# A change to a kernel

A Trainium2 kernel in Tile for eight cores. Each change is traced through the code before it is run; then its result is given, and at the end why.

## The inputs

From the reference program:

~~~python
kernel_name = 'mk_adj_preln_d4_adj_r2_0ffb12'
~~~

The reference program's inputs, by name, type and shape, before any split over the cores:

~~~text
x: bfloat16 [8, 2048, 128]
adj: bfloat16 [2048, 2048]
L0_gnn_W: bfloat16 [128, 128]
L1_gnn_W: bfloat16 [128, 128]
L1_gnn_a: bfloat16 [256, 1]
L2_gnn_Wg0: bfloat16 [128, 128]
L2_gnn_bg0: bfloat16 [128]
L2_gnn_Wg1: bfloat16 [128, 128]
L2_gnn_bg1: bfloat16 [128]
L2_gnn_Wih: bfloat16 [4, 512, 128]
L2_gnn_Whh: bfloat16 [4, 512, 128]
L2_gnn_bih: bfloat16 [4, 512]
L2_gnn_bhh: bfloat16 [4, 512]
L3_gnn_W1: bfloat16 [256, 128]
L3_gnn_b1: bfloat16 [256]
L3_gnn_g1: bfloat16 [256]
L3_gnn_be1: bfloat16 [256]
L3_gnn_W2: bfloat16 [128, 256]
L3_gnn_b2: bfloat16 [128]
L3_gnn_g2: bfloat16 [128]
L3_gnn_be2: bfloat16 [128]
~~~

## The kernel

This version passes the check below.

~~~python
import concourse.bass as bass
from concourse import masks, mybir
from concourse.libnrt import PhysicalAddress, get_dma_mask_from_physical, logical_to_physical_core_id
BF = mybir.dt.bfloat16
F32 = mybir.dt.float32
ALU = mybir.AluOpType
ACT = mybir.ActivationFunctionType
AX = mybir.AxisListType.X
GRP = [list(range(8))]
EPS = 1e-5
def input_shard_spec():
    return {"x": (("core_a", "core_b", "hbm"), None, None)}
def kernel(tc, ins, outs):
    nc = tc.nc
    V, S_, G_, PE, SY = nc.vector, nc.scalar, nc.gpsimd, nc.tensor, nc.sync
    out = outs[0]
    adj = ins["adj"]
    pid = nc.sync.partition_id()
    with (
        tc.sbuf_pool(name="const", bufs=1) as C,
        tc.sbuf_pool(name="work", bufs=1) as W,
        tc.psum_pool(name="ps", bufs=1) as PS,
    ):
        E1 = tc.sbuf_pool(name="early", bufs=1)
        X = E1.__enter__()
        class Ring:
            def __init__(self, banks):
                self.b, self.i = banks, 0
            def __call__(self, shape, dt, name="rb"):
                k = self.b[self.i % len(self.b)]
                self.i += 1
                return PS.tile(shape, dt, name=name, tag=f"b{k}")
        def bank(i, shape=(128, 512), dt=F32, name="bk"):
            return PS.tile(list(shape), dt, name=name, tag=f"b{i}")
        idn = C.tile([128, 128], BF, name="idn")
        masks.make_identity(nc, idn[:])
        ones = C.tile([128, 128], BF, name="ones")
        V.memset(ones[:], 1.0)
        zeros = C.tile([128, 512], BF, name="zeros")
        V.memset(zeros[:], 0.0)
        mhalf = C.tile([128, 16], F32, name="mhalf")
        V.memset(mhalf[:], -0.5)
        def zstart(ps_ap):
            PE.matmul(ps_ap, lhsT=zeros[:, 0:128], rhs=zeros[:, 0:ps_ap.shape[-1]], start=True, stop=False, skip_group_check=True)
        def after(a, b):
            tc.add_manual_dep(a.ins, b.ins.name, mybir.DependencyInfo(mybir.DependencyClass.NoSync, mybir.DependencyReason.DATA), reason="issue order")
        def throttle(a, b):
            tc.add_manual_dep(a.ins, b.ins.name, mybir.DependencyInfo(mybir.DependencyClass.Sync, mybir.DependencyReason.DATA), reason="few loads in flight")
        SM = X.tile([128, 16, 2048], BF, name="SM")
        AT = C.tile([128, 16, 2048], BF, name="AT")
        xin = X.tile([128, 16, 129], BF, name="xin", tag="xin")
        off = pid * 256
        asl, acol = [], []
        for t in range(2):
            a = X.tile([128, 2048], BF, name=f"asl{t}", tag="pt", bufs=2)
            SY.dma_start(out=a[:], in_=adj[bass.ds(off + t * 128, 128), :])
            asl.append(a)
        for t in range(2):
            a = X.tile([128, 8, 256], BF, name=f"acol{t}", tag="ptp", bufs=2)
            SY.dma_start(out=a[:], in_=adj[t * 1024:(t + 1) * 1024, bass.ds(off, 256)].rearrange("(t p) m -> p t m", p=128))
            acol.append(a)
        w0 = C.tile([128, 128], BF, name="w0")
        w1e = C.tile([128, 130], BF, name="w1e")
        wg0 = C.tile([128, 128], BF, name="wg0")
        wg1 = C.tile([128, 128], BF, name="wg1")
        l3w1 = W.tile([128, 2, 128], BF, name="l3w1")
        l3w2 = W.tile([128, 2, 128], BF, name="l3w2")
        rows = W.tile([64, 128], BF, name="rows")
        V.memset(rows[:], 0.0)
        bgr = C.tile([1, 2, 128], BF, name="bgr")
        bg0b = C.tile([128, 128], BF, name="bg0b")
        dgb = C.tile([128, 16, 1], BF, name="dgb")
        rowlist = [("L1_gnn_a", 2), ("L2_gnn_bg0", 1), ("L2_gnn_bg1", 1), ("L3_gnn_g1", 2), ("L3_gnn_be1", 2),
                   ("L3_gnn_g2", 1), ("L3_gnn_be2", 1), ("L2_gnn_bih", 16), ("L2_gnn_bhh", 16)]
        rpos, r = {}, 0
        small = [(w1e[:, 0:128], ins["L1_gnn_W"][:, :])]
        for nm, n in rowlist:
            src = ins[nm]
            src = src.rearrange("a b -> (a b)") if len(src.shape) == 2 else src[:]
            small.append((rows[r:r + n, :], src.rearrange("(r c) -> r c", c=128)))
            rpos[nm] = r
            r += n
        small += [
            (l3w1[:], ins["L3_gnn_W1"].rearrange("(b q) d -> q b d", q=128)),
            (l3w2[:], ins["L3_gnn_W2"].rearrange("q (b h) -> q b h", b=2)),
            (wg0[:], ins["L2_gnn_Wg0"][:, :]), (wg1[:], ins["L2_gnn_Wg1"][:, :]),
            (bg0b[:], ins["L2_gnn_bg0"][:].unsqueeze(0).to_broadcast([128, 128])),
            (bgr[:, 1, :], ins["L2_gnn_bg1"][:].unsqueeze(0)),
            (dgb[:], bass.AP(adj.tensor if hasattr(adj, "tensor") else adj, 0, [[2049, 128], [2049 * 128, 16], [1, 1]]))]
        S_.dma_start(out=xin[:, :, 0:128], in_=ins["x"][0].rearrange("(t p) f -> p t f", p=128))
        S_.dma_start(out=w0[:], in_=ins["L0_gnn_W"][:, :])
        fly = []
        for k in range(16):
            d = SY.dma_start(out=SM[:, k, :], in_=adj[k * 128:(k + 1) * 128, :])
            if 3 <= k < 9:
                throttle(d, fly[k - 3])
            fly.append(d)
            if k >= 8:
                for d, s in small[(k - 8) * 2:(k - 8) * 2 + 2]:
                    SY.dma_start(out=d, in_=s)
        for d, s in small[16:]:
            SY.dma_start(out=d, in_=s)
        tp = Ring([4, 5, 6, 7])
        dpk = W.tile([128, 2, 4], F32, name="dpk")
        for t in range(2):
            rj = W.tile([128, 2048], BF, name="rj", tag="h")
            S_.activation(rj[:], asl[t][:], ACT.Copy, accum_out=dpk[:, t, 2:3])
        pcs = bank(0, [128, 2], name="pcs")
        for t in range(2):
            for j in range(16):
                PE.matmul(pcs[:, t:t + 1], lhsT=acol[j // 8][:, j % 8, t * 128:(t + 1) * 128], rhs=ones[:, 0:1], start=(j == 0), stop=(j == 15), skip_group_check=True)
        V.tensor_copy(dpk[:, :, 3], pcs[:])
        for t in range(2):
            for hf in range(2):
                p = tp([128, 1024], BF)
                for j in range(8):
                    PE.transpose(p[:, j * 128:(j + 1) * 128], acol[hf][:, j, t * 128:(t + 1) * 128], idn[:])
                ssl = W.tile([128, 1024], BF, name="ssl", tag="zc", bufs=3)
                V.tensor_tensor(ssl[:], p[:], asl[t][:, hf * 1024:(hf + 1) * 1024], ALU.add)
                S_.activation(ssl[:], ssl[:], ACT.Relu, accum_out=dpk[:, t, hf:hf + 1])
        ds = W.tile([128, 2], F32, name="ds")
        e0 = W.tile([128, 2], F32, name="e0")
        pk = W.tile([128, 2, 3], F32, name="pk")
        V.tensor_copy(pk[:, :, 1:3], dpk[:, :, 2:4])
        V.tensor_tensor(ds[:], dpk[:, :, 0], dpk[:, :, 1], ALU.add)
        V.tensor_scalar(e0[:], ds[:], 0.0, 2.0, ALU.is_equal, ALU.mult)
        V.scalar_tensor_tensor(ds[:], ds[:], 1.0, e0[:], ALU.mult, ALU.add)
        V.tensor_scalar(ds[:], ds[:], 0.5, None, ALU.mult)
        G_.tensor_tensor(pk[:, :, 0], ds[:], mhalf[:, 0:2], ALU.pow)
        dd = W.tile([128, 16, 3], F32, name="dd")
        with tc.collective(replica_groups=GRP, shared_outs=[dd[:]], sems=1) as cc:
            (recv,) = cc.sems
            n = cc.remote_dma_broadcast_einops(dd[:].rearrange("p (r t) k -> p r (t k)", r=8), pk[:].rearrange("p t k -> p (t k)"), remote_sem=recv, repeat="R p f -> S p R f")
            got_dd = cc.wait_inc(recv, n, acquire=[dd[:]])
        q = C.tile([128, 16], F32, name="q")
        iq = C.tile([128, 16], F32, name="iq")
        nhq = C.tile([128, 16], F32, name="nhq")
        V.tensor_copy(q[:], dd[:, :, 0])
        V.reciprocal(iq[:], q[:])
        V.tensor_scalar(nhq[:], q[:], -0.5, None, ALU.mult)
        xt = C.tile([128, 16, 128], F32, name="xt")
        def ln_stats(src, ts, rs=None):
            nt = len(ts)
            st = W.tile([128, 4, 6], F32, name="st", tag="st", bufs=2)
            mv = W.tile([128, 4, 2], F32, name="mv", tag="mv", bufs=4)
            if rs is None:
                rs = W.tile([128, 4], F32, name="rs", tag="rs", bufs=4)
            for u, t in enumerate(ts):
                V.bn_stats(st[:, u, :], src[:, t, :])
                V.bn_aggr(mv[:, u, :], st[:, u, :])
            V.tensor_scalar(rs[:, 0:nt], mv[:, 0:nt, 1], EPS, None, ALU.add)
            G_.tensor_tensor(rs[:, 0:nt], rs[:, 0:nt], mhalf[:, 0:nt], ALU.pow)
            return mv, rs
        def ln_nb(mv, rs, nt):
            nb = W.tile([128, 4], F32, name="nb", tag="nb", bufs=4)
            V.tensor_scalar(nb[:, 0:nt], mv[:, 0:nt, 0], -1.0, None, ALU.mult)
            G_.tensor_tensor(nb[:, 0:nt], nb[:, 0:nt], rs[:, 0:nt], ALU.mult)
            return nb
        C4 = [list(range(c * 4, c * 4 + 4)) for c in range(4)]
        h = W.tile([128, 16, 128], BF, name="h", tag="h")
        hw = W.tile([128, 16, 129], BF, name="hw", tag="hb")
        rs0 = W.tile([128, 16], F32, name="rs0")
        xb = Ring([1, 2, 3])
        for c in range(4):
            mv, rs = ln_stats(xin[:, :, 0:128], C4[c], rs0[:, c * 4:c * 4 + 4])
            p = xb([128, 512], BF)
            for u, t in enumerate(C4[c]):
                V.tensor_scalar(h[:, t, :], xin[:, t, 0:128], mv[:, u, 0:1], 0.0, ALU.subtract, ALU.max)
                PE.transpose(p[:, u * 128:(u + 1) * 128], h[:, t, :], idn[:])
            hT = W.tile([128, 512], BF, name="hT", tag="zc", bufs=3)
            V.tensor_copy(hT[:], p[:])
            p = xb([128, 4, 128], F32)
            for u, t in enumerate(C4[c]):
                PE.matmul(p[:, u, :], lhsT=hT[:, u * 128:(u + 1) * 128], rhs=w0[:], start=True, stop=True)
            S_.activation(hw[:, c * 4:c * 4 + 4, 0:128], p[:], ACT.Copy)
        hq = W.tile([128, 16, 128], BF, name="hq", tag="h")
        hd = X.tile([128, 16, 128], BF, name="hd", tag="Gr")
        V.tensor_tensor(nhq[:], nhq[:], rs0[:], ALU.mult)
        V.tensor_tensor(iq[:], iq[:], rs0[:], ALU.mult)
        for t in range(16):
            V.tensor_scalar(hq[:, t, :], hw[:, t, 0:128], nhq[:, t:t + 1], None, ALU.mult)
        acc = [bank(i, name="acc") for i in range(4)]
        for c in range(4):
            zstart(acc[c][:])
        def r3(ap):
            return ap.rearrange("p (j c) -> p j c", c=128)
        def mask_step(k):
            kc = slice(k * 128, (k + 1) * 128)
            V.tensor_scalar(SM[:, 0:k + 1, kc], AT[:, 0:k + 1, kc], 0.0, None, ALU.not_equal)
            if k:
                V.tensor_scalar(SM[:, k, 0:k * 128], AT[:, k, 0:k * 128], 0.0, None, ALU.not_equal)
        cols = C.tile([128, 64], F32, name="cols")
        colsb = C.tile([128, 2], BF, name="colsb")
        w1T = C.tile([128, 256], BF, name="w1T")
        w2T = C.tile([128, 2, 128], BF, name="w2T")
        wT = W.tile([128, 128], BF, name="wT")
        lb = C.tile([128, 16], F32, name="lb")
        wa1 = W.tile([128, 1], F32, name="wa1")
        wa1b = C.tile([128, 128], BF, name="wa1b")
        def weight_prep():
            p = tp([128, 1024], BF)
            for j in range(2):
                PE.transpose(p[:, j * 128:(j + 1) * 128], l3w1[:, j, :], idn[:])
                PE.transpose(p[:, 256 + j * 128:256 + (j + 1) * 128], l3w2[:, j, :], idn[:])
            PE.transpose(p[:, 512:640], w1e[:, 0:128], idn[:])
            PE.transpose(p[:, 640:704], rows[:], idn[0:64, 0:64])
            V.tensor_copy(wT[:], p[:, 512:640])
            V.tensor_copy(cols[:], p[:, 640:704])
            V.tensor_copy(colsb[:], p[:, 640:642])
            V.tensor_copy(w1T[:], p[:, 0:256])
            V.tensor_copy(w2T[:], p[:, 256:512].rearrange("p (b c) -> p b c", b=2))
            a0, a1 = rpos["L2_gnn_bih"], rpos["L2_gnn_bhh"]
            V.tensor_tensor(lb[:], cols[:, a0:a0 + 16], cols[:, a1:a1 + 16], ALU.add)
            p = tp([128, 2], F32)
            PE.matmul(p[:], lhsT=wT[:], rhs=colsb[:], start=True, stop=True)
            V.tensor_copy(w1e[:, 128:129], p[:, 1:2])
            V.tensor_copy(w1e[:, 129:130], p[:, 0:1])
            V.tensor_copy(wa1[:], p[:, 0:1])
            V.tensor_scalar(wa1b[:], ones[:], wa1[:, 0:1], None, ALU.mult)
        POOLK = (2, 3, 4, 5, 6, 7, 8, 9, 10, 11, 12, 13)
        def row_part(k):
            sv = SM[:, k, 0:k * 128]
            V.tensor_scalar(sv, sv, 0.0, None, ALU.max)
            for j in range(k):
                PE.matmul(acc[j // 4][:, (j % 4) * 128:(j % 4) * 128 + 128], lhsT=SM[:, k, j * 128:(j + 1) * 128], rhs=hq[:, k, :], start=False, stop=False, skip_group_check=True)
        for k in range(16):
            kc = slice(k * 128, (k + 1) * 128)
            for hf in range(2):
                p = tp([128, 1024], BF)
                for j in range(8):
                    jj = hf * 8 + j
                    PE.transpose(p[:, j * 128:(j + 1) * 128], SM[:, k, jj * 128:(jj + 1) * 128], idn[:])
                S_.activation(AT[:, hf * 8:hf * 8 + 8, kc], r3(p[:]), ACT.Copy)
                n = min(8, k + 1 - hf * 8)
                if n > 0:
                    sv = SM[:, hf * 8:hf * 8 + n, kc]
                    V.tensor_tensor(sv, r3(p[:, 0:n * 128]), sv, ALU.add)
                    V.tensor_scalar(sv, sv, 0.0, None, ALU.max)
            ak = acc[k // 4][:, (k % 4) * 128:(k % 4) * 128 + 128]
            if k:
                sv = SM[:, k, 0:k * 128]
                ti = (G_ if k in POOLK else V).tensor_tensor(sv, sv, AT[:, k, 0:k * 128], ALU.add)
                if k == POOLK[0]:
                    after(ti, got_dd)
            if k > 1:
                row_part(k - 1)
            for j in range(k + 1):
                PE.matmul(ak, lhsT=SM[:, j, kc], rhs=hq[:, j, :], start=False, stop=False, skip_group_check=True)
            if k == 15:
                row_part(15)
            if k >= 5:
                mask_step(k - 5)
            if 6 <= k < 10:
                c = k - 6
                for t in C4[c]:
                    S_.activation(hd[:, t, :], hw[:, t, 0:128], ACT.Copy, scale=iq[:, t:t + 1])
                PE.matmul(acc[c][:], lhsT=idn[:], rhs=hd[:, c * 4:c * 4 + 4, :], start=False, stop=False, skip_group_check=True)
            if k == 11:
                weight_prep()
        x2 = C.tile([128, 16, 128], F32, name="x2")
        h = W.tile([128, 16, 128], BF, name="h", tag="h")
        Gr = X.tile([128, 2048], BF, name="Gr", tag="Gr")
        JORD = [0, 1, 2, 3, 4, 5, 6, 7, 8, 9, 10, 11, 12, 13, 14, 15]
        ATILES = (1, 5, 9)
        PTILES = (2, 6, 10, 14)
        whf = X.tile([128, len(ATILES), 129], BF, name="whf")
        s12 = W.tile([128, 16, 2], F32, name="s12")
        E2 = W.tile([128, 16], F32, name="E2")
        T2 = W.tile([128, 16], F32, name="T2")
        NT2 = W.tile([128, 16], F32, name="NT2")
        F2 = W.tile([128, 16], F32, name="F2")
        tpb = Ring([4, 5, 6, 7])
        lnv = {}
        def stage_a(c):
            r0 = W.tile([128, 4, 128], BF, name="r0", tag="r0", bufs=2)
            for u in range(4):
                t = c * 4 + u
                S_.activation(r0[:, u, :], acc[c][:, u * 128:(u + 1) * 128], ACT.Relu, scale=q[:, t:t + 1])
            (V if c == 0 else G_).tensor_tensor(xt[:, c * 4:c * 4 + 4, :], xin[:, c * 4:c * 4 + 4, 0:128], r0[:], ALU.add)
            mv, rs = ln_stats(xt, C4[c])
            lnv[c] = (mv, rs, ln_nb(mv, rs, 4))
        def stage_b(c):
            mv, rs, nb = lnv[c]
            p = tpb([128, 512], BF)
            for u, t in enumerate(C4[c]):
                if u % 2:
                    V.tensor_scalar(h[:, t, :], xt[:, t, :], mv[:, u, 0:1], rs[:, u:u + 1], ALU.subtract, ALU.mult)
                else:
                    S_.activation(h[:, t, :], xt[:, t, :], ACT.Relu, scale=rs[:, u:u + 1], bias=nb[:, u:u + 1])
                PE.transpose(p[:, u * 128:(u + 1) * 128], h[:, t, :], idn[:])
            hT = W.tile([128, 512], BF, name="hT", tag="zc", bufs=3)
            V.tensor_scalar(hT[:], p[:], 0.0, None, ALU.max)
            p = tpb([128, 512], F32)
            PE.matmul(p[:], lhsT=wa1b[:], rhs=hT[:], start=True, stop=True)
            S_.activation(Gr[:, c * 512:(c + 1) * 512], p[:], ACT.Exp, scale=0.8)
            pw = []
            for v in range(2):
                p = tpb([128, 2, 256], F32)
                pw.append(p)
                cv = slice(c * 4 + v * 2, c * 4 + v * 2 + 2)
                for u in range(2):
                    w = v * 2 + u
                    PE.matmul(p[:, u, 0:130], lhsT=hT[:, w * 128:(w + 1) * 128], rhs=w1e[:], start=True, stop=True)
                S_.activation(E2[:, cv], p[:, :, 128], ACT.Exp)
                S_.activation(T2[:, cv], p[:, :, 128], ACT.Exp, scale=-0.8)
                S_.activation(F2[:, cv], p[:, :, 128], ACT.Exp, scale=0.2)
            c4 = slice(c * 4, c * 4 + 4)
            V.tensor_copy(whx[:, c4, 128], E2[:, c4])
            for v in range(2):
                t0 = c * 4 + v * 2
                V.tensor_tensor(whx[:, t0:t0 + 2, 0:128], pw[v][:, :, 0:128], E2[:, t0:t0 + 2].unsqueeze(2).to_broadcast([128, 2, 128]), ALU.mult)
                for u in range(2):
                    t = t0 + u
                    if t in ATILES:
                        i = ATILES.index(t)
                        S_.activation(whf[:, i, 0:128], pw[v][:, u, 0:128], ACT.Copy, scale=F2[:, t:t + 1])
                        V.tensor_copy(whf[:, i, 128:129], F2[:, t:t + 1])
                V.tensor_copy(s12[:, t0:t0 + 2, :], pw[v][:, :, 128:130])
            V.tensor_scalar(NT2[:, c4], T2[:, c4], -1.0, None, ALU.mult)
        stage_a(0)
        mask_step(11)
        stage_a(1)
        whx = W.tile([128, 16, 129], BF, name="whx", tag="hb")
        stage_b(0)
        stage_a(2)
        mask_step(12)
        stage_b(1)
        stage_a(3)
        mask_step(13)
        stage_b(2)
        mask_step(14)
        stage_b(3)
        mask_step(15)
        att = [bank(i, [128, 387], name="att") for i in range(6)]
        aview = [att[t // 3][:, (t % 3) * 129:(t % 3) * 129 + 129] for t in range(16)]
        for b in range(6):
            zstart(att[b][:])
        pts = {}
        def prep(j):
            kind = "a" if j in ATILES else "p" if j in PTILES else "d"
            pt = X.tile([128, 2048], BF, name="pt" + kind, tag={"a": "pta", "p": "ptp", "d": "pt"}[kind], bufs=2)
            if kind == "a":
                S_.activation(pt[:], Gr[:], ACT.Relu, bias=NT2[:, j:j + 1])
            else:
                V.tensor_scalar(pt[:], Gr[:], T2[:, j:j + 1], None, ALU.max)
            if kind == "p":
                G_.tensor_tensor(pt[:], pt[:], SM[:, j, :], ALU.mult)
            pts[j] = pt
        def finish_(j):
            pt = pts.pop(j)
            if j in ATILES:
                for t in range(16):
                    PE.matmul(aview[t], lhsT=SM[:, j, t * 128:(t + 1) * 128], rhs=whf[:, ATILES.index(j), :], start=False, stop=False, skip_group_check=True)
            if j not in PTILES:
                V.tensor_tensor(pt[:], pt[:], SM[:, j, :], ALU.mult)
            for t in range(16):
                PE.matmul(aview[t], lhsT=pt[:, t * 128:(t + 1) * 128], rhs=whx[:, j, :], start=False, stop=False, skip_group_check=True)
        order = [j for j in range(16)]
        early = [j for j in order if j in PTILES or j in ATILES]
        dts = [j for j in order if j not in early]
        prep(PTILES[0])
        prep(ATILES[0])
        done_p = done_a = 1
        for j in order:
            if j in dts:
                prep(j)
            if j in ATILES and done_a < len(ATILES):
                prep(ATILES[done_a])
                done_a += 1
            if j == PTILES[done_p - 1] - 1 and done_p < len(PTILES):
                prep(PTILES[done_p])
                done_p += 1
            finish_(j)
        dinv = C.tile([128, 16], F32, name="dinv")
        V.tensor_tensor(dinv[:], dd[:, :, 1], dd[:, :, 2], ALU.add)
        V.scalar_tensor_tensor(dinv[:], dinv[:], 1.0, dgb[:, :, 0], ALU.add, ALU.subtract)
        G_.tensor_tensor(dinv[:], dinv[:], mhalf[:], ALU.pow)
        rd = W.tile([128, 16], F32, name="rd")
        for b in range(6):
            n = min(3, 16 - b * 3)
            V.reciprocal(rd[:, b * 3:b * 3 + n], att[b][:].rearrange("p (t k) -> p t k", k=129)[:, 0:n, 128])
            for u in range(n):
                t = b * 3 + u
                if u == 2:
                    S_.activation(x2[:, t, :], aview[t][:, 0:128], ACT.Copy, scale=rd[:, t:t + 1])
                    G_.tensor_tensor(x2[:, t, :], x2[:, t, :], xt[:, t, :], ALU.add)
                else:
                    V.scalar_tensor_tensor(x2[:, t, :], aview[t][:, 0:128], rd[:, t:t + 1], xt[:, t, :], ALU.mult, ALU.add)
        E1.__exit__(None, None, None)
        E2_ = tc.sbuf_pool(name="late", bufs=1, reuse_waits="tile")
        L = E2_.__enter__()
        AB = [6, 7, 0, 1]
        rg = Ring([2, 3, 4, 5])
        rsb = W.tile([128, 16], BF, name="rsb")
        dinvb = W.tile([128, 16], BF, name="dinvb")
        rsB = L.tile([128, 2048], BF, name="rsB")
        dinvB = L.tile([128, 2048], BF, name="dinvB")
        V.tensor_copy(rsb[:], dd[:, :, 1])
        V.tensor_copy(dinvb[:], dinv[:])
        h = W.tile([128, 16, 128], BF, name="h", tag="h")
        for c in range(4):
            mv, rs = ln_stats(x2, C4[c])
            nb = ln_nb(mv, rs, 4)
            for u, t in enumerate(C4[c]):
                if u % 2:
                    V.tensor_scalar(h[:, t, :], x2[:, t, :], mv[:, u, 0:1], rs[:, u:u + 1], ALU.subtract, ALU.mult)
                    V.tensor_scalar(h[:, t, :], h[:, t, :], 0.0, None, ALU.max)
                else:
                    S_.activation(h[:, t, :], x2[:, t, :], ACT.Relu, scale=rs[:, u:u + 1], bias=nb[:, u:u + 1])
        wihT = L.tile([128, 2048], BF, name="wihT")
        whhT = L.tile([128, 2048], BF, name="whhT")
        wraw = []
        for nm in ("L2_gnn_Wih", "L2_gnn_Whh"):
            src = L.tile([128, 16, 128], BF, name="wraw", tag="wraw", bufs=2)
            SY.dma_start(out=src[:], in_=ins[nm].rearrange("p (g q) h -> q (p g) h", q=128))
            wraw.append(src)
        def lstm_w(i, hf):
            p = rg([128, 1024], BF)
            for j in range(8):
                PE.transpose(p[:, j * 128:(j + 1) * 128], wraw[i][:, hf * 8 + j, :], idn[:])
            S_.activation((wihT, whhT)[i][:, hf * 1024:(hf + 1) * 1024], p[:], ACT.Copy)
        def row_bc(dst, src, c, ring=rg):
            p = ring([128, 512], F32)
            for u in range(4):
                t = c * 4 + u
                PE.matmul(p[:, u * 128:(u + 1) * 128], lhsT=src[:, t:t + 1].to_broadcast([128, 128]), rhs=idn[:], start=True, stop=True)
            S_.activation(dst[:, c * 512:(c + 1) * 512], p[:], ACT.Copy)
        acc = [bank(i, name="acc") for i in AB]
        for m in range(16):
            for c in range(4):
                PE.matmul(acc[c][:], lhsT=h[:, m, :], rhs=AT[:, m, c * 512:(c + 1) * 512], start=(m == 0), stop=(m == 15))
            if 4 <= m < 8:
                row_bc(rsB, rsb, m - 4)
            if 8 <= m < 12:
                lstm_w((m - 8) // 2, m % 2)
            if m >= 12:
                row_bc(dinvB, dinvb, m - 12)
        h1 = W.tile([128, 16, 128], BF, name="h1", tag="hb")
        for c in range(4):
            ag = W.tile([128, 512], BF, name="ag", tag="zc" if c % 2 else "r0", bufs=2 + c % 2)
            (S_.activation(ag[:], acc[c][:], ACT.Copy) if c % 2 == 0 else V.tensor_copy(ag[:], acc[c][:]))
            p = rg([128, 4, 128], F32)
            c4 = slice(c * 4, c * 4 + 4)
            for u in range(4):
                t = c * 4 + u
                PE.matmul(p[:, u, :], lhsT=ag[:, u * 128:(u + 1) * 128], rhs=wg0[:], start=True, stop=(c % 2 == 0))
                if c % 2:
                    PE.matmul(p[:, u, :], lhsT=rsB[0:1, t * 128:(t + 1) * 128], rhs=bg0b[0:1, :], start=False, stop=True)
                else:
                    V.scalar_tensor_tensor(h1[:, t, :], bg0b[:], dd[:, t, 1:2], p[:, u, :], ALU.mult, ALU.add)
            if c % 2:
                S_.activation(h1[:, c4, :], p[:], ACT.Relu)
            else:
                V.tensor_scalar(h1[:, c4, :], h1[:, c4, :], 0.0, None, ALU.max)
        hl = L.tile([128, 2048], BF, name="hl")
        LB = [2, 4, 5, 4]
        lacc, lag = {}, {}
        def l2b_mm(c, m0, m1):
            if m0 == 0:
                lacc[c] = bank(LB[c], name="acc")
            for m in range(m0, m1):
                PE.matmul(lacc[c][:], lhsT=h1[:, m, :], rhs=AT[:, m, c * 512:(c + 1) * 512], start=(m == 0), stop=(m == 15))
            if m1 == 16:
                lag[c] = W.tile([128, 512], BF, name="ag", tag="zc", bufs=3)
                V.tensor_copy(lag[c][:], lacc[c][:])
        def l2b_fin(c):
            cs = slice(c * 512, (c + 1) * 512)
            p = bank(LB[c], name="pm")
            PE.matmul(p[:], lhsT=wg1[:], rhs=lag[c][:], start=True, stop=False)
            PE.matmul(p[:], lhsT=bgr[:, 1, :], rhs=rsB[0:1, cs], start=False, stop=True)
            V.tensor_scalar(hl[:, cs], p[:], 0.0, None, ALU.max)
        rings = [Ring([6, 7, 0]), Ring([1, 2, 3]), Ring([4, 5])]
        def chain(parts, ci):
            for pp, lo, hi in parts:
                nw = (hi - lo) // pp
                hv = hl[:, lo:lo + nw * pp].rearrange("p (w s) -> p w s", s=pp)
                cst = hprev = None
                pre = {}
                def xmm(gi, s):
                    p = rings[ci]([128, 512], F32, name="lp")
                    wsl = slice((pp - 1) * 512 + gi * 128, (pp - 1) * 512 + gi * 128 + 128)
                    PE.matmul(p[:, 0:nw], lhsT=wihT[:, wsl], rhs=hv[:, :, s], start=True, stop=(s == 0))
                    pre[gi] = (p, wsl)
                for s in range(pp):
                    g = {}
                    for gi in ((0, 2, 3) if s == 0 else (0, 2, 1, 3)):
                        if gi not in pre:
                            xmm(gi, s)
                        p, wsl = pre.pop(gi)
                        if s:
                            PE.matmul(p[:, 0:nw], lhsT=whhT[:, wsl], rhs=hprev[:, 0:nw], start=False, stop=True)
                        gt = L.tile([128, 512], BF, name=f"g{gi}", tag=f"g{gi}{ci}", bufs=2)
                        S_.activation(gt[:, 0:nw], p[:, 0:nw], ACT.Tanh if gi == 2 else ACT.Sigmoid,
                                      bias=lb[:, (pp - 1) * 4 + gi:(pp - 1) * 4 + gi + 1])
                        g[gi] = gt
                    cn = L.tile([128, 512], BF, name="cn", tag=f"cn{ci}", bufs=3)
                    V.tensor_tensor(cn[:, 0:nw], g[0][:, 0:nw], g[2][:, 0:nw], ALU.mult)
                    if s:
                        V.tensor_tensor(cst[:, 0:nw], cst[:, 0:nw], g[1][:, 0:nw], ALU.mult)
                        V.tensor_tensor(cn[:, 0:nw], cn[:, 0:nw], cst[:, 0:nw], ALU.add)
                    cst = cn
                    yield
                    th = L.tile([128, 512], BF, name="th", tag=f"th{ci}", bufs=2)
                    S_.activation(th[:, 0:nw], cn[:, 0:nw], ACT.Tanh)
                    if s == pp - 1:
                        V.tensor_tensor(hv[:, :, s], th[:, 0:nw], g[3][:, 0:nw], ALU.mult)
                    else:
                        hprev = L.tile([128, 512], BF, name="hp", tag=f"hp{ci}", bufs=2)
                        V.tensor_tensor(hprev[:, 0:nw], th[:, 0:nw], g[3][:, 0:nw], ALU.mult)
                        for gi in (0, 2, 1, 3)[:len(rings[ci].b)]:
                            xmm(gi, s + 1)
                    yield
        chains = [
            chain([(1, 0, 512), (1, 512, 768), (2, 0, 768), (3, 0, 768), (4, 0, 768)], 0),
            chain([(1, 768, 1024), (1, 1024, 1536), (2, 768, 1536), (3, 768, 1536), (4, 768, 1536)], 1),
            chain([(1, 1536, 2048), (2, 1536, 2048), (3, 1536, 2046), (4, 1536, 2048)], 2),
        ]
        phases = [22, 22, 20]
        def go(*cs):
            for c in cs:
                if phases[c]:
                    phases[c] -= 1
                    next(chains[c])
        h3 = W.tile([128, 16, 128], BF, name="h", tag="h")
        a3, lnx = {}, {}
        groups = [[0, 1, 2], [3, 4, 5], [6, 7, 8], [9, 10, 11], [12, 13], [14, 15]]
        xr = Ring([1])
        xe = Ring([1, 3])
        def x3a(gi):
            ts = groups[gi]
            nt = len(ts)
            p = (xr if gi < 4 else xe)([128, 512], BF)
            for u, t in enumerate(ts):
                PE.transpose(p[:, u * 128:(u + 1) * 128], hl[:, t * 128:(t + 1) * 128], idn[:])
            tsl = slice(ts[0], ts[-1] + 1)
            V.tensor_tensor(x2[:, tsl, :], x2[:, tsl, :], p[:, 0:nt * 128].rearrange("p (u f) -> p u f", f=128), ALU.add)
            mv, rs = ln_stats(x2, ts)
            G_.tensor_tensor(rs[:, 0:nt], rs[:, 0:nt], dinv[:, tsl], ALU.mult)
            lnx[gi] = (mv, rs, ln_nb(mv, rs, nt) if gi >= 4 else None)
        def x3h(gi):
            mv, rs, nb = lnx[gi]
            for u, t in enumerate(groups[gi]):
                if gi < 4 or u == 1:
                    V.tensor_scalar(h3[:, t, :], x2[:, t, :], mv[:, u, 0:1], rs[:, u:u + 1], ALU.subtract, ALU.mult)
                else:
                    S_.activation(h3[:, t, :], x2[:, t, :], ACT.Relu, scale=rs[:, u:u + 1], bias=nb[:, u:u + 1])
            for u, t in enumerate(groups[gi]):
                if gi < 4 or u == 1:
                    V.tensor_scalar(h3[:, t, :], h3[:, t, :], 0.0, None, ALU.max)
        def x3mm(ms, cl):
            for c in cl:
                if c not in a3:
                    a3[c] = bank((6, 7, 0, 2)[c], name="acc")
            for m in ms:
                for c in cl:
                    PE.matmul(a3[c][:], lhsT=h3[:, m, :], rhs=AT[:, m, c * 512:(c + 1) * 512], start=(m == 0), stop=False, skip_group_check=True)
        ET = mybir.EngineType
        with tc.manual_schedule(engines={ET.PE, ET.Activation, ET.DVE}):
            l2b_mm(0, 0, 16)
            l2b_mm(1, 0, 4)
            l2b_fin(0)
            l2b_mm(1, 4, 12)
            go(0)
            l2b_mm(1, 12, 16)
            l2b_mm(2, 0, 4)
            go(0)
            l2b_fin(1)
            l2b_mm(2, 4, 12)
            go(0, 1)
            l2b_mm(2, 12, 16)
            l2b_mm(3, 0, 4)
            go(0, 0, 1)
            l2b_fin(2)
            l2b_mm(3, 4, 10)
            go(1, 0)
            l2b_mm(3, 10, 16)
            go(0, 1, 1)
            go(0)
            l2b_fin(3)
            go(1, 0, 2)
            while phases[0]:
                go(1, 2, 0)
            rings[1] = Ring([2, 3])
            go(1)
            x3a(0)
            go(2)
            x3a(1)
            go(1, 2)
            x3h(0)
            go(1, 2)
            x3h(1)
            go(1)
            x3mm(groups[0], range(3))
            go(2, 1)
            x3mm(groups[1], range(3))
            while phases[1]:
                go(2, 1)
            go(2)
            x3a(2)
            go(2)
            x3a(3)
            go(2)
            x3h(2)
            go(2)
            x3h(3)
            go(2)
            x3mm(groups[2], range(3))
            go(2)
            x3mm(groups[3], range(3))
            while phases[2]:
                go(2)
            x3a(4)
            x3a(5)
            x3mm(range(12), [3])
            x3h(4)
            x3h(5)
        acc, h = a3, h3
        z = L.tile([128, 2, 2048], BF, name="z")
        st1 = W.tile([128, 2, 4, 6], F32, name="st1")
        for c in range(4):
            cs = slice(c * 512, (c + 1) * 512)
            for m in range(12, 16):
                PE.matmul(acc[c][:], lhsT=h[:, m, :], rhs=AT[:, m, cs], start=False, stop=False, skip_group_check=True)
            for u in range(4):
                PE.matmul(acc[c][:, u * 128:(u + 1) * 128], lhsT=h[:, c * 4 + u, :], rhs=idn[:], start=False, stop=True, skip_group_check=True)
            ag = W.tile([128, 512], BF, name="ag", tag="zc", bufs=3)
            V.tensor_tensor(ag[:], acc[c][:], dinvB[:, cs], ALU.mult)
            for b in range(2):
                p = rg([128, 512], F32)
                PE.matmul(p[:], lhsT=w1T[:, b * 128:(b + 1) * 128], rhs=ag[:], start=True, stop=True)
                V.bn_stats(st1[:, b, c, :], p[:])
                S_.activation(z[:, b, cs], p[:], ACT.Copy)
        x3b = W.tile([128, 16, 128], BF, name="x3b", tag="hb")
        x3T = L.tile([128, 2048], BF, name="x3T")
        for c in range(4):
            G_.tensor_copy(x3b[:, c * 4:c * 4 + 4, :], x2[:, c * 4:c * 4 + 4, :])
            p = rg([128, 512], BF)
            for u in range(4):
                PE.transpose(p[:, u * 128:(u + 1) * 128], x3b[:, c * 4 + u, :], idn[:])
            S_.activation(x3T[:, c * 512:(c + 1) * 512], p[:], ACT.Copy)
        def bn_scale(st, nb_, gname, bname, uid):
            ev = W.tile([128, 8, nb_ * 24], F32, name=f"ev{uid}")
            with tc.collective(replica_groups=GRP, shared_outs=[ev[:]], sems=1) as cc:
                (recv,) = cc.sems
                n = cc.remote_dma_broadcast_einops(ev[:], st[:].rearrange("p b c k -> p (b c k)"), remote_sem=recv, repeat="R p f -> S p R f")
                cc.wait_inc(recv, n, acquire=[ev[:]])
            m2 = W.tile([128, nb_, 2], F32, name=f"m2{uid}")
            e2 = W.tile([128, nb_, 192], F32, name=f"e2{uid}")
            sc = W.tile([128, nb_], F32, name=f"sc{uid}")
            bi = W.tile([128, nb_], F32, name=f"bi{uid}")
            for b in range(nb_):
                V.tensor_copy(e2[:, b, :].rearrange("p (r k) -> p r k", r=8), ev[:, :, b * 24:(b + 1) * 24])
                V.bn_aggr(m2[:, b, :], e2[:, b, :])
            V.tensor_scalar(sc[:], m2[:, :, 1], EPS, None, ALU.add)
            G_.tensor_tensor(sc[:], sc[:], mhalf[:, 0:nb_], ALU.pow)
            g0, b0 = rpos[gname], rpos[bname]
            V.tensor_tensor(sc[:], sc[:], cols[:, g0:g0 + nb_], ALU.mult)
            V.tensor_tensor(bi[:], m2[:, :, 0], sc[:], ALU.mult)
            V.tensor_tensor(bi[:], cols[:, b0:b0 + nb_], bi[:], ALU.subtract)
            return sc, bi
        sc1, bi1 = bn_scale(st1, 2, "L3_gnn_g1", "L3_gnn_be1", "a")
        hz = L.tile([128, 2, 2048], BF, name="hz")
        st2 = W.tile([128, 1, 4, 6], F32, name="st2")
        for c in range(4):
            cs = slice(c * 512, (c + 1) * 512)
            o2 = bank((6, 7, 0, 1)[c], name="o2")
            for b in range(2):
                if b == 0:
                    S_.activation(hz[:, b, cs], z[:, b, cs], ACT.Relu, scale=sc1[:, b:b + 1], bias=bi1[:, b:b + 1])
                else:
                    V.tensor_scalar(hz[:, b, cs], z[:, b, cs], sc1[:, b:b + 1], bi1[:, b:b + 1], ALU.mult, ALU.add)
                    V.tensor_scalar(hz[:, b, cs], hz[:, b, cs], 0.0, None, ALU.max)
                PE.matmul(o2[:], lhsT=w2T[:, b, :], rhs=hz[:, b, cs], start=(b == 0), stop=(b == 1))
            V.bn_stats(st2[:, 0, c, :], o2[:])
        ob = L.tile([128, 16, 128], BF, name="ob")
        x3v = x3T[:].rearrange("f (p t) -> f t p", t=16)
        hzv = hz[:].rearrange("f b (p t) -> f b t p", t=16)
        fin = [rg([128, 4, 128], F32, name="fin") for c in range(4)]
        for c in range(4):
            zstart(fin[c][:].rearrange("p u f -> p (u f)"))
            for u in range(4):
                PE.matmul(fin[c][:, u, :], lhsT=x3v[:, c * 4 + u, :], rhs=idn[:], start=False, stop=False, skip_group_check=True)
        sc2, bi2 = bn_scale(st2, 1, "L3_gnn_g2", "L3_gnn_be2", "b")
        dsc = W.tile([128, 128], BF, name="dsc")
        dbi = W.tile([128, 128], BF, name="dbi")
        w2s = W.tile([128, 2, 128], BF, name="w2s")
        V.tensor_scalar(dsc[:], idn[:], sc2[:, 0:1], None, ALU.mult)
        p = bank(6, [128, 128], name="scb")
        PE.matmul(p[:], lhsT=ones[:], rhs=dsc[:], start=True, stop=True)
        V.tensor_scalar(dbi[:], idn[:], bi2[:, 0:1], None, ALU.mult)
        for b in range(2):
            V.tensor_tensor(w2s[:, b, :], w2T[:, b, :], p[:], ALU.mult)
        for c in range(4):
            for u in range(4):
                PE.matmul(fin[c][:, u, :], lhsT=ones[:], rhs=dbi[:], start=False, stop=False, skip_group_check=True)
        for c in range(4):
            for u in range(4):
                for b in range(2):
                    PE.matmul(fin[c][:, u, :], lhsT=hzv[:, b, c * 4 + u, :], rhs=w2s[:, b, :], start=False, stop=True, skip_group_check=True)
            if c % 2:
                S_.activation(ob[:, c * 4:c * 4 + 4, :], fin[c][:], ACT.Copy)
            else:
                V.tensor_copy(ob[:, c * 4:c * 4 + 4, :], fin[c][:])
        obf = ob[:].rearrange("p t f -> p (t f)")
        halves = [AT[:, 0:4, :].rearrange("p a (b c) -> p (a b) c", c=1024), AT[:, 4:8, :].rearrange("p a (b c) -> p (a b) c", c=1024)]
        def route(src, node, rank):
            home = src - src % 8
            a = logical_to_physical_core_id(home + rank, node, trn_type="TRN2")
            b = logical_to_physical_core_id(home, node, trn_type="TRN2")
            return PhysicalAddress.from_phys(b), get_dma_mask_from_physical(a, b)
        with tc.collective(replica_groups=GRP, shared_outs=[halves[0], halves[1]], sems=2) as cc:
            for arm in tc.SwitchCoreId([mybir.EngineType.Pool]):
                rank = arm.logical % 8
                if rank:
                    to, mask = route(arm.logical, arm.node_id_4, rank)
                    for hf in range(2):
                        cc.remote_dma(halves[hf][:, rank, :], obf[:, hf * 1024:(hf + 1) * 1024], remote_sem=cc.sems[hf],
                                      pid=to.pnc, routing_id=to.rid, dma_engine_mask=mask)
                else:
                    cc.wait_entry_barrier(synchronizes=[halves[0], halves[1]])
                    n = sum(bin(route(arm.logical, arm.node_id_4, r)[1]).count("1") for r in range(1, 8))
                    for hf in range(2):
                        cc.wait_inc(cc.sems[hf], n, acquire=[halves[hf]])
        for hf in range(2):
            for b in range(8):
                src = halves[hf][:, b, :] if b else obf[:, hf * 1024:(hf + 1) * 1024]
                (SY if b % 2 else S_).dma_start(out=out[b].rearrange("(p t) f -> p (t f)", p=128)[:, hf * 1024:(hf + 1) * 1024], in_=src)
        E2_.__exit__(None, None, None)
~~~

## The check

Each version is built for the chip and then run in the instruction-level simulator with its race detector on. The run must end, and the outputs must be finite and agree with the reference within bounds. A version can fail by a data race, a semaphore race, a deadlock, NaN or inf, wrong values, a read of memory that it has not written, or a refusal by the build. The simulator fills memory that was never written with NaN and refuses most reads of bytes that still belong to an earlier tile. Tile gives a tile its slot at its first write; tiles of one tag take their slots in the order in which the code first writes them, while other ready work may be reordered; a deadlock over slots is found when the kernel is built.

## Change 1, to the kernel above

~~~diff
--- before.py
+++ after.py
@@ -147,6 +147,7 @@
                 rs = W.tile([128, 4], F32, name="rs", tag="rs", bufs=4)
             for u, t in enumerate(ts):
                 V.bn_stats(st[:, u, :], src[:, t, :])
+            for u in range(nt):
                 V.bn_aggr(mv[:, u, :], st[:, u, :])
             V.tensor_scalar(rs[:, 0:nt], mv[:, 0:nt, 1], EPS, None, ALU.add)
             G_.tensor_tensor(rs[:, 0:nt], rs[:, 0:nt], mhalf[:, 0:nt], ALU.pow)
@@ -547,13 +548,12 @@
             for u, t in enumerate(groups[gi]):
                 if gi < 4 or u == 1:
                     V.tensor_scalar(h3[:, t, :], h3[:, t, :], 0.0, None, ALU.max)
-        def x3mm(ms, cl):
-            for c in cl:
+        def x3mm_some(todo, n):
+            for _ in range(min(n, len(todo))):
+                m, c = todo.pop(0)
                 if c not in a3:
                     a3[c] = bank((6, 7, 0, 2)[c], name="acc")
-            for m in ms:
-                for c in cl:
-                    PE.matmul(a3[c][:], lhsT=h3[:, m, :], rhs=AT[:, m, c * 512:(c + 1) * 512], start=(m == 0), stop=False, skip_group_check=True)
+                PE.matmul(a3[c][:], lhsT=h3[:, m, :], rhs=AT[:, m, c * 512:(c + 1) * 512], start=(m == 0), stop=False, skip_group_check=True)
         ET = mybir.EngineType
         with tc.manual_schedule(engines={ET.PE, ET.Activation, ET.DVE}):
             l2b_mm(0, 0, 16)
@@ -578,40 +578,42 @@
             go(0)
             l2b_fin(3)
             go(1, 0, 2)
-            while phases[0]:
-                go(1, 2, 0)
+            while phases[0] > 2:
+                go(1, 0, 1, 0, 2)
+            go(1, 0, 1, 0)
             rings[1] = Ring([2, 3])
-            go(1)
+            mm = []
             x3a(0)
-            go(2)
+            go(1, 2)
             x3a(1)
             go(1, 2)
             x3h(0)
+            mm += [(m, c) for m in groups[0] for c in range(3)]
             go(1, 2)
             x3h(1)
-            go(1)
-            x3mm(groups[0], range(3))
-            go(2, 1)
-            x3mm(groups[1], range(3))
+            mm += [(m, c) for m in groups[1] for c in range(3)]
             while phases[1]:
-                go(2, 1)
-            go(2)
+                x3mm_some(mm, 2)
+                go(1, 2)
             x3a(2)
+            x3mm_some(mm, 3)
             go(2)
             x3a(3)
+            x3mm_some(mm, 3)
             go(2)
             x3h(2)
+            mm += [(m, 3) for m in range(6)]
+            x3mm_some(mm, 3)
             go(2)
             x3h(3)
-            go(2)
-            x3mm(groups[2], range(3))
-            go(2)
-            x3mm(groups[3], range(3))
+            mm += [(m, c) for m in range(6, 12) for c in range(4)]
             while phases[2]:
+                x3mm_some(mm, 4)
                 go(2)
             x3a(4)
+            x3mm_some(mm, 4)
             x3a(5)
-            x3mm(range(12), [3])
+            x3mm_some(mm, 99)
             x3h(4)
             x3h(5)
         acc, h = a3, h3
@@ -633,7 +635,7 @@
         x3b = W.tile([128, 16, 128], BF, name="x3b", tag="hb")
         x3T = L.tile([128, 2048], BF, name="x3T")
         for c in range(4):
-            G_.tensor_copy(x3b[:, c * 4:c * 4 + 4, :], x2[:, c * 4:c * 4 + 4, :])
+            S_.activation(x3b[:, c * 4:c * 4 + 4, :], x2[:, c * 4:c * 4 + 4, :], ACT.Copy)
             p = rg([128, 512], BF)
             for u in range(4):
                 PE.transpose(p[:, u * 128:(u + 1) * 128], x3b[:, c * 4 + u, :], idn[:])
~~~

### Trace

1. Hunks in order.
- `ln_stats`: one loop over `bn_stats` and `bn_aggr` becomes two. It touches `st` (tag "st", bufs=2) and `mv` (tag "mv", bufs=4).
- `x3mm` becomes `x3mm_some(todo, n)`, which pops (m, c) pairs. It touches `a3` tiles on banks 6, 7, 0, 2, and `h3` and `AT`.
- The schedule inside `tc.manual_schedule`: the order of `go`, the point where `rings[1]` changes to `Ring([2, 3])`, the place of `x3a`/`x3h`, and the list `mm`. It touches tags b0 to b7 and the chain tags.
- `x3b` copy: GpSimd becomes ScalarE, with `x2` F32 in SBUF read and `x3b` BF in SBUF written.

2. `ln_stats`. For nt=4, `bn_stats` writes `st[:, 0..3, :]`, then `bn_aggr` reads `st[:, u, :]` into `mv[:, u, :]`. `st` has four slots of 6 per tile and each u has its own, so no row is overwritten before it is read. The groups of 3 and 2 use u below 4. All of it is VectorE, with read-after-write synchronised by Tile. The reordering leaves the values alone.

3. `x3b`. `S_.activation(x3b[...], x2[...], ACT.Copy)` reads fp32 SBUF and writes bf16 SBUF, which ScalarE may do. `x2` is complete after `x3a(5)`, and the PE transposes read `x3b` afterwards. This lies outside the manual schedule. Nothing is wrong here.

4. `x3mm_some` coverage. Pairs queued: 9 for group 0, 9 for group 1, then (0..5, 3), which is 6, then m=6..11 with c=0..3, which is 24. Together that is 48 = 12 × 4, and `x3mm_some(mm, 99)` drains what is left. For c=0, 1, 2 the first pair is (0, c), and for c=3 it is (0, 3), so `start=(m == 0)` comes first in each bank. Each `a3[c]` owns a whole bank, so no start clears another group's bits. Rows 6..11 are queued only after `x3h(2)` and `x3h(3)`. The sums are complete and ordered.

5. Phase counts up to the changed loop, from `phases = [22, 22, 20]`. The unchanged calls are `go(0)`, `go(0)`, `go(0, 1)`, `go(0, 0, 1)`, `go(1, 0)`, `go(0, 1, 1)`, `go(0)`, `go(1, 0, 2)`.
Chain 0 advances 1+1+1+2+1+1+1+1 = 9, chain 1 advances 1+1+1+2+1 = 6, chain 2 advances 1. Remaining: 13, 16, 19.

6. The new loop, `while phases[0] > 2: go(1, 0, 1, 0, 2)`. Each trip takes 2 from chain 0, 2 from chain 1, 1 from chain 2.
First trip: 11, 14, 18. Third: 7, 10, 16. Sixth and last: 1, 4, 13; the loop ends as 1 is not above 2.
`go(1, 0, 1, 0)` then gives: chain 1 to 3, chain 0 to 0, chain 1 to 2, and the last 0 is skipped by `if phases[c]`. State at `rings[1] = Ring([2, 3])`: 0, 2, 13.
Under the old loop, 13 trips of `go(1, 2, 0)` left chain 1 at 3. The parity differs.

7. Where does chain 1 stand with 20 of 22 phases done? Its parts take 2, 2, 4, 6 and 8 phases. Fourteen phases finish the first four parts; six more are s=0, 1, 2 of the pp=4 part. The 20th phase is the second half of s=2, which ends with
`for gi in (0, 2, 1, 3)[:len(rings[ci].b)]: xmm(gi, s + 1)`.
At that time `rings[1]` is still `Ring([1, 2, 3])`, of length 3, so `xmm` runs for gates 0, 2, 1 at s=3. Three consecutive ring draws cover banks 1, 2 and 3 once each, whatever the index. Each tile is kept by `pre[gi] = (p, wsl)`, with `stop=(s == 0)` false. One of the three is on b1.

8. Who finishes those tiles? Only phase 21: `pre.pop(gi)`, then the `whhT` matmul with `stop=True`, then the `S_.activation` that evacuates `p`. Phase 21 is issued by the next `go` that names chain 1.

9. What comes between? After the ring change the code has `mm = []`, `x3a(0)`, then `go(1, 2)`. `x3a(0)` with gi=0 uses `xr = Ring([1])`, so `p = ...([128, 512], BF)` is a tile of tag b1. The pool `ps` has bufs=1, so that tag has one slot. The first write of the new tile is `PE.transpose(p[:, 0:128], hl[...], idn[:])`.
Can this transpose get the slot? The slot is held by a chain-1 `lp` tile that still has a matmul and an activation to come.

10. Could the scheduler move phase 21 ahead? The block is `tc.manual_schedule(engines={ET.PE, ET.Activation, ET.DVE})`, so PE instructions keep the written order. The transpose stands before the `whhT` matmul on PE. The transpose needs the release of the b1 `lp` tile; the release needs the `whhT` matmul and its activation; the matmul is behind the transpose on the same queue. The Trainium skill's TensorE page lets only LDWEIGHTS be pulled ahead, while matmuls start and complete in program order, so the chip would not escape either. That is a closed cycle.

11. Cross-check with the passing order. There chain 1 had 19 phases done at the ring change: the first half of s=2, with every gate's `lp` popped and evacuated and `pre` empty. `rings[1] = Ring([2, 3])` came next, then `go(1)`, which drew only two tiles, on b2 and b3. So b1 was free for `x3a(0)`. The deleted `go(1)` before `x3a(0)` was the step that made the switch safe.

12. The rest, briefly. `while phases[1]` runs zero trips, since two of the three `go(1, 2)` calls already exhaust chain 1; `mm` is merely drained later. `a3[3]` on bank 2 is first drawn after chain 1 ends, and `a3[0..2]` on 6, 7, 0 after chain 0 ends. In phase 21, gate 3 draws b2 after gates 0, 2, 1 have been evacuated. No second cycle appears.

13. Weighing. The cycle on b1 between `x3a(0)` and chain 1's phase 21 rests on fixed counts (phases[1] = 2) and a fixed PE order, so it is met on every schedule, and before any value is produced. Slot deadlocks are found when the kernel is built. The forecast is a deadlock.

Verdict before the run: it deadlocks (chance of passing: 4 in 100).

### Result

The version deadlocked.

~~~text
concourse.bass_interp.DeadlockException: Deadlock detected!
Tile rb_2759 (needed by I-2760, InstMatmult from kernel.py::535) is waiting for a slot of tag 'b1' of pool 'ps' (bufs=1); all of that tag's slots are held by lp_2755.
If the tiles on a line above must be live at the same time, raise bufs= for their tag or give some of them another tag.
Core 0, ins I-2761, InstMatmult from kernel.py::535 deadlocked waiting for instruction I-2760, InstMatmult from kernel.py::535 to start in instruction I-2761
Core 0, ins I-2762, InstMatmult from kernel.py::535 deadlocked waiting for instruction I-2761, InstMatmult from kernel.py::535 to start in instruction I-2762
Core 0, ins I-2763, InstTensorTensor from kernel.py::537 deadlocked waiting for instruction I-2762, InstMatmult from kernel.py::535 to complete in instruction I-2763
Core 0, ins I-2763, InstTensorTensor from kernel.py::537 deadlocked waiting for instruction I-2760, InstMatmult from kernel.py::535 to complete in instruction I-2763
Core 0, ins I-2767, InstBNStats from kernel.py::149 deadlocked waiting for instruction I-2763, InstTensorTensor from kernel.py::537 to complete in instruction I-2767
Core 0, ins I-2768, InstBNStats from kernel.py::149 deadlocked waiting for instruction I-2763, InstTensorTensor from kernel.py::537 to complete in instruction I-2768
Core 0, ins I-2768, InstBNStats from kernel.py::149 deadlocked waiting for instruction I-2767, InstBNStats from kernel.py::149 to start in instruction I-2768
Core 0, ins I-2769, InstBNStats from kernel.py::149 deadlocked waiting for instruction I
~~~

## Trying a fix

Step 10 of the trace found this fault. rb_2759 is the b1 tile of x3a(0), I-2760 its transpose at line 535, and lp_2755 the chain 1 tile still in pre. The repair runs phase 21 before x3a(0), so go(1) moves there.

~~~diff
--- before.py
+++ after.py
@@ -584,6 +584,7 @@
             rings[1] = Ring([2, 3])
             mm = []
+            go(1)
             x3a(0)
-            go(1, 2)
+            go(2)
             x3a(1)
             go(1, 2)
~~~

Phase 21 pops gates 0, 2 and 1 and evacuates banks 1, 2 and 3; only then does gate 3 draw b2. So b1 is free at x3a(0). Chain 1 still gets its last phase at the next go(1, 2), before x3a(2) reads its columns and before a3[3] takes bank 2. The totals of 22 and 20 phases stay. The remaining risk is a second fault in the later matmul list or the ScalarE copy, which looks small. Chance of passing: 90 in 100.

The patched version passed the check.

The run confirms that the patched order builds, ends and gives values within bounds; it was not run on a chip. The patch cures the fault by order alone: it adds no dependency by hand. It gives up only issuing `x3a(0)` ahead of phase 21. The `while phases[1]` loop still makes zero trips, so its `x3mm_some(mm, 2)` stays unused and its place could be mended. No run tested the `ln_stats` or ScalarE hunk alone.

## Why change 1 failed

A one-slot PSUM tag passes on only after the last use of its tile, so no use of the old tile may wait, directly or through the fixed order of an engine in `manual_schedule`, for the next tile's first write. The rule comes from Tile's slot allocation and the fixed PE order. Before the change, chain 1 stood at an odd phase count when the ring was swapped. With `pre` empty, its next prefetch drew only b2 and b3.

On a chip. The build stops while the instructions are being ordered, so no program exists and nothing reaches a chip.

The trace in hindsight. One sentence is false: step 11 ends by saying that the deleted `go(1)` made the switch safe in the passing order. There `pre` was already empty at the ring change, so b1 was free for `x3a(0)` without that call; the odd phase count made the switch safe. Only in the changed order does a `go(1)` at that place free b1, as the patched version shows. Steps 5 to 10 decided the case, and their counts hold. Step 7 left open which gate sits on b1: the ring's 35 earlier draws put gates 0, 2 and 1 on banks 3, 1 and 2, so it is gate 2. Step 12's claim that no second cycle appears agrees with the patched version, which passes with the rest of the schedule unchanged.

To carry over. When a hand-ordered schedule changes how many generator phases run before a ring of PSUM banks is swapped, recount the phases and list the prefetched tiles still open. Any tile with a pending reader must be consumed before another tile takes its one-slot tag, and no instruction that its readers need may stand behind that tile's first write on an engine of fixed order.
